# First full version of the two-layer graph-attention kernel with residual layer norm: hand-synchronised five-engine pipeline over 32 batches

A Trainium2 kernel in raw Bass, reviewed for correctness before it was run.

## The reference

~~~python
import numpy as np
import jax
import jax.numpy as jnp
def _softmax(x, axis=-1):
    return jax.nn.softmax(x, axis=axis)
def _gelu(x):
    return jax.nn.gelu(x, approximate=True)
def _silu(x):
    return jax.nn.silu(x)
def _sigmoid(x):
    return jax.nn.sigmoid(x)
def _layernorm(x, axis=-1, eps=1e-05):
    m = jnp.mean(x, axis=axis, keepdims=True)
    v = jnp.var(x, axis=axis, keepdims=True)
    return (x - m) / jnp.sqrt(v + eps)
def _scatter_add(tgt, idx, src, axis=0):
    return tgt.at[idx].add(src)
def _segment_sum(src, seg, n):
    return jax.ops.segment_sum(src, seg, n)
kernel_name = 'mk_adj_resnorm_d1_adj_r2_8bceb8'
def setup_inputs(seed: int=0):
    np.random.seed(seed)
    _w = jnp.asarray
    def _rec_inputs():
        import jax
        import jax.numpy as jnp
        _gk = jax.random.key(seed)
        x = -0.0004039 + 1 * jax.random.normal(jax.random.fold_in(_gk, 1), (32, 256, 384), jnp.float32)
        _a = jax.random.bernoulli(jax.random.fold_in(_gk, 2), 0.0625, (32, 256, 256))
        _af = _a.astype(jnp.float32)
        adj = _af
        return (x, adj)
    x, adj = _rec_inputs()
    def _L0_gnn_setup():
        import jax, jax.numpy as jnp
        import numpy as np
        B, S, H, L = (32, 256, 384, 2)
        def _layer_norm(z, a, b, eps=0.001):
            mu = jnp.mean(z, axis=-1, keepdims=True)
            sigma = jnp.std(z, axis=-1, keepdims=True, ddof=1)
            return (z - mu) / (sigma + eps) * a + b
        key = jax.random.key(seed)
        ks = jax.random.split(key, 6)
        hidden_state = jax.random.normal(ks[0], (B, S, H), dtype=jnp.float32)
        adjacency_matrix = (jax.random.uniform(ks[1], (B, S, S)) < 0.2).astype(jnp.float32)
        W_left = 0.05 * jax.random.normal(ks[2], (L, H, H), dtype=jnp.float32)
        W_right = 0.05 * jax.random.normal(ks[3], (L, H, H), dtype=jnp.float32)
        W_lin = 0.05 * jax.random.normal(ks[4], (L, H, H), dtype=jnp.float32)
        b_lin = jnp.zeros((L, H), dtype=jnp.float32)
        ln_a = jnp.ones((L, H), dtype=jnp.float32)
        ln_b = jnp.zeros((L, H), dtype=jnp.float32)
        return {'hidden_state': hidden_state, 'adjacency_matrix': adjacency_matrix, 'W_left': W_left, 'W_right': W_right, 'W_lin': W_lin, 'b_lin': b_lin, 'ln_a': ln_a, 'ln_b': ln_b}
    _L0_gnn_all = _L0_gnn_setup()
    _L0_gnn_in = {k: v for k, v in _L0_gnn_all.items() if k in ('W_left', 'W_right', 'W_lin', 'b_lin', 'ln_a', 'ln_b')}
    del _L0_gnn_all
    return {'x': x, 'adj': adj, 'L0_gnn_W_left': _L0_gnn_in['W_left'], 'L0_gnn_W_right': _L0_gnn_in['W_right'], 'L0_gnn_W_lin': _L0_gnn_in['W_lin'], 'L0_gnn_b_lin': _L0_gnn_in['b_lin'], 'L0_gnn_ln_a': _L0_gnn_in['ln_a'], 'L0_gnn_ln_b': _L0_gnn_in['ln_b']}
def reference(x, adj, L0_gnn_W_left, L0_gnn_W_right, L0_gnn_W_lin, L0_gnn_b_lin, L0_gnn_ln_a, L0_gnn_ln_b):
    import jax
    import jax.numpy as jnp
    def _L0_gnn_ref(hidden_state, adjacency_matrix, W_left, W_right, W_lin, b_lin, ln_a, ln_b):
        import jax, jax.numpy as jnp
        import numpy as np
        B, S, H, L = (32, 256, 384, 2)
        def _layer_norm(z, a, b, eps=0.001):
            mu = jnp.mean(z, axis=-1, keepdims=True)
            sigma = jnp.std(z, axis=-1, keepdims=True, ddof=1)
            return (z - mu) / (sigma + eps) * a + b
        temper = float(np.sqrt(H))
        adj = adjacency_matrix
        adj_tri = jnp.triu(adj, k=1)
        diag_mask = jnp.triu(adj, k=0) - adj_tri
        h = hidden_state
        for l in range(L):
            m_left = jnp.einsum('bsh,oh->bso', h, W_left[l])
            m_right = jnp.einsum('bsh,oh->bso', h, W_right[l])
            u_left = jnp.einsum('bih,bjh->bij', h, m_left) / temper
            u_right = jnp.einsum('bih,bjh->bij', h, m_right) / temper
            u = u_left * adj_tri + u_left * diag_mask + u_right * jnp.swapaxes(adj_tri, 1, 2)
            delta_exp_u = jnp.exp(u) * adj
            attention = delta_exp_u / (jnp.sum(delta_exp_u, axis=2, keepdims=True) + 1e-10)
            h_lin = jnp.einsum('bsh,oh->bso', h, W_lin[l]) + b_lin[l]
            ctx = jnp.matmul(attention, h_lin)
            h = jax.nn.relu(_layer_norm(ctx, ln_a[l], ln_b[l]))
        return h
    x = _layernorm(x + _L0_gnn_ref(x, adj, L0_gnn_W_left, L0_gnn_W_right, L0_gnn_W_lin, L0_gnn_b_lin, L0_gnn_ln_a, L0_gnn_ln_b), axis=-1)
    return x
_drawn_inputs = setup_inputs
def setup_inputs(seed=0):
    import zlib
    import numpy as np
    out = dict(_drawn_inputs(seed))
    spreads = {'L0_gnn_b_lin': (0.0, 0.1), 'L0_gnn_ln_a': (1.0, 0.2), 'L0_gnn_ln_b': (0.0, 0.1)}
    factors = {}
    for name, (base, spread) in spreads.items():
        noise = np.random.default_rng([zlib.crc32(name.encode()), seed]).standard_normal(out[name].shape)
        drawn = base * np.exp(spread * noise) if base else spread * noise
        out[name] = jnp.asarray(drawn.astype(out[name].dtype))
    for name, factor in factors.items():
        out[name] = (out[name] * factor).astype(out[name].dtype)
    return out
~~~

## The kernel

A first version; none has passed the check yet.

The kernel runs both attention layers and the closing residual layer norm for 32 batches, two batches interleaved, with every engine working on neighbouring slots of one software pipeline. Scores are built transposed, so the exponentials feed the context matmul directly. A pair of ones columns in `hl` yields the softmax denominator, which is folded into the layer-norm denominator. Each fp32 matmul is split into three float32r passes over high and low parts, and explicit semaphore counts derived from `Slot.done`, `done_batch` and `done_own` order all buffers.

~~~python
from contextlib import ExitStack
import concourse.bass as bass
from concourse import mybir
F32 = mybir.dt.float32
F32R = mybir.dt.float32r
ALU = mybir.AluOpType
ACT = mybir.ActivationFunctionType
P = 128
PAIR = 2
PHASES = 4
LN_EPS = 1e-3
SUM_EPS = 1e-10
OUT_EPS = 1e-5
PASSES = (("hi", "hi"), ("lo", "hi"), ("hi", "lo"))
class Slot:
    def __init__(self, pair, phase):
        self.pair, self.phase = pair, phase
        self.parity = phase % PAIR
        self.layer = phase // PAIR
        self.batch = pair * PAIR + self.parity
    def shift(self, d):
        return Slot(self.pair + (self.phase + d) // PHASES, (self.phase + d) % PHASES)
    def done(self, per_slot, k):
        n = self.pair * (PHASES * per_slot) + (self.phase * per_slot + k)
        return max(n, 0) if isinstance(n, int) else n
    def done_batch(self, per_batch, k):
        n = self.pair * (PAIR * per_batch) + (self.parity * per_batch + k)
        return max(n, 0) if isinstance(n, int) else n
    def done_own(self, per, k):
        n = self.pair * per + k
        return max(n, 0) if isinstance(n, int) else n
def build(nc, x, adj, w_left, w_right, w_lin, b_lin, ln_a, ln_b, out):
    B, S, H = x.shape
    L = w_left.shape[0]
    NS, NH = S // P, H // P
    assert S == 2 * P and H == 3 * P and L == 2 and B % PAIR == 0
    PAIRS = B // PAIR
    TEMPER = float(H) ** 0.5
    SCORES = 3 * P
    HL = H + 2
    DDOF = (H / (H - 1.0)) ** 0.5
    with ExitStack() as ctx:
        def sb(name, shape, dt=F32):
            return ctx.enter_context(nc.sbuf_tensor(name, shape, dt))
        def bank(name, shape):
            return ctx.enter_context(nc.psum_tensor(name, shape, F32))
        def sem(name):
            return ctx.enter_context(nc.semaphore(name))
        def parts(name, shape):
            return {"hi": sb(name + "_hi", shape, F32R), "lo": sb(name + "_lo", shape, F32R)}
        wr = parts("wr", [P, L, NH, H])
        wl = parts("wl", [P, L, NH, H])
        wt = parts("wt", [P, L, NH, H])
        w_stage = sb("w_stage", [P, 3, NH, H])
        b_row = sb("b_row", [P, L, H])
        a_row = sb("a_row", [P, H])
        c_row = sb("c_row", [P, H])
        a_col = sb("a_col", [P, NH])
        c_col = sb("c_col", [P, NH])
        ident = sb("ident", [P, P])
        half = sb("half", [P, NS])
        neg_half = sb("neg_half", [P, NS])
        x_stage = sb("x_stage", [P, PAIR, NS, H])
        x_res = sb("x_res", [P, PAIR, NS, H])
        adj_stage = sb("adj_stage", [P, PAIR, NS, S])
        mask = sb("mask", [P, PAIR, NS, SCORES])
        adj_t = sb("adj_t", [P, PAIR, NS, S])
        ht = parts("ht", [P, PAIR, NH, S])
        hl = parts("hl", [P, PAIR, NS, HL])
        y = sb("y", [P, PAIR, NS, H])
        h_full = sb("h_full", [P, NH, S])
        g = parts("g", [P, NH, 2 * S])
        hl_full = sb("hl_full", [P, NS, H])
        masked = sb("masked", [P, NS, SCORES])
        expd = sb("expd", [P, NS, S])
        p_full = sb("p_full", [P, NS, S])
        pt = parts("pt", [P, NS, S])
        z = sb("z", [P, NS, H])
        stats = sb("stats", [P, NS, 6])
        moments = sb("moments", [P, NS, 2])
        sum_eps = sb("sum_eps", [P, NS])
        std = sb("std", [P, NS])
        denom = sb("denom", [P, NS])
        inv_std = sb("inv_std", [P, NS])
        shift = sb("shift", [P, NS])
        out_stats = sb("out_stats", [P, NS, 6])
        out_moments = sb("out_moments", [P, NS, 2])
        out_var = sb("out_var", [P, NS])
        out_inv = sb("out_inv", [P, PAIR, NS])
        out_mean = sb("out_mean", [P, PAIR, NS])
        out_shift = sb("out_shift", [P, NS])
        proj = [bank(f"proj{c}", [P, 2 * S]) for c in range(NH)]
        score = [bank(f"score{j}", [P, 2 * S]) for j in range(NS)]
        ctx_ps = bank("ctx_ps", [P, NS, 2 * S])
        tr = bank("tr", [P, 2 * S])
        tr_bank = [tr[:, 0:S], ctx_ps[:, 0, 0:S], ctx_ps[:, 1, 0:S]]
        w_loaded = [[sem(f"w{l}{n}_loaded") for n in ("right", "left", "lin")] for l in range(L)]
        rows_loaded = sem("rows_loaded")
        x_loaded = [sem(f"x_loaded{p}") for p in range(PAIR)]
        adj_loaded = [sem(f"adj_loaded{p}") for p in range(PAIR)]
        x_copied = [sem(f"x_copied{p}") for p in range(PAIR)]
        stored = [sem(f"stored{p}") for p in range(PAIR)]
        consts_ready = sem("consts_ready")
        ident_filled = sem("ident_filled")
        ones_ready = sem("ones_ready")
        wt_done = sem("wt_done")
        w_hi_ready = sem("w_hi_ready")
        w_lo_ready = sem("w_lo_ready")
        transposed = sem("transposed")
        h_full_ready = sem("h_full_ready")
        ht_hi_ready = sem("ht_hi_ready")
        ht_lo_ready = sem("ht_lo_ready")
        g_done = sem("g_done")
        g_hi_ready = sem("g_hi_ready")
        g_lo_ready = sem("g_lo_ready")
        hl_done = sem("hl_done")
        hl_full_ready = sem("hl_full_ready")
        hl_hi_ready = sem("hl_hi_ready")
        hl_lo_ready = sem("hl_lo_ready")
        score_done = sem("score_done")
        masked_ready = sem("masked_ready")
        summed_ready = sem("summed_ready")
        exp_ready = sem("exp_ready")
        p_full_ready = sem("p_full_ready")
        p_hi_ready = sem("p_hi_ready")
        p_lo_ready = sem("p_lo_ready")
        ctx_done = sem("ctx_done")
        stats_ready = sem("stats_ready")
        moments_ready = sem("moments_ready")
        std_ready = sem("std_ready")
        denom_ready = sem("denom_ready")
        inv_ready = sem("inv_ready")
        shift_ready = sem("shift_ready")
        adj_done = sem("adj_done")
        adj_t_ready = sem("adj_t_ready")
        mask_ready = sem("mask_ready")
        z_ready = sem("z_ready")
        centred_ready = sem("centred_ready")
        scaled_ready = sem("scaled_ready")
        resid_ready = sem("resid_ready")
        out_stats_ready = sem("out_stats_ready")
        out_moments_ready = sem("out_moments_ready")
        out_var_ready = sem("out_var_ready")
        out_inv_ready = sem("out_inv_ready")
        out_shift_ready = sem("out_shift_ready")
        out_ready = sem("out_ready")
        def x_dram(b):
            return x[b].rearrange("(n p) h -> p n h", p=P)
        block = ctx.enter_context(nc.Block())
        def run_slots(eng, slot, first, last):
            first()
            for phase in (0, 1):
                slot(Slot(0, phase), at_start=(phase == 0), at_end=False)
            with eng.Fori(0, PAIRS - 1) as pair:
                for phase in (2, 3):
                    slot(Slot(pair, phase), at_start=False, at_end=False)
                for phase in (0, 1):
                    slot(Slot(pair + 1, phase), at_start=False, at_end=False)
            for phase in (2, 3):
                slot(Slot(PAIRS - 1, phase), at_start=False, at_end=(phase == 3))
            last()
        LAST = Slot(PAIRS - 1, PHASES - 1)
        @block.sync
        def _(sp):
            def load(b, parity):
                sp.dma_start(x_stage[:, parity], x_dram(b)).then_inc(x_loaded[parity], 16)
                sp.dma_start(adj_stage[:, parity],
                             adj[b].rearrange("(n p) j -> p n j", p=P)).then_inc(adj_loaded[parity], 16)
            def first():
                load(0, 0)
                for n, w in enumerate((w_right, w_left, w_lin)):
                    sp.dma_start(w_stage[:, n], w[0].rearrange("(k p) h -> p k h", p=P)).then_inc(w_loaded[0][n], 16)
                load(1, 1)
                sp.wait_ge(w_lo_ready, 5)
                for n, w in enumerate((w_right, w_left, w_lin)):
                    sp.dma_start(w_stage[:, n], w[1].rearrange("(k p) h -> p k h", p=P)).then_inc(w_loaded[1][n], 16)
            def slot(s, at_start, at_end):
                p = s.parity
                if s.layer == 0:
                    sp.wait_ge(x_loaded[p], s.done_own(16, 16))
                    sp.wait_ge(resid_ready, s.done_batch(NS, -NS))
                    sp.dma_start(x_res[:, p], x_stage[:, p]).then_inc(x_copied[p], 16)
                    if isinstance(s.pair, int) and s.pair == PAIRS - 1:
                        return
                    sp.wait_ge(x_copied[p], s.done_own(16, 16))
                    sp.wait_ge(transposed, s.done(NH, NH))
                    sp.wait_ge(mask_ready, s.done_batch(1, 1))
                    sp.dma_start(x_stage[:, p], x_dram(s.batch + PAIR)).then_inc(x_loaded[p], 16)
                    sp.dma_start(adj_stage[:, p],
                                 adj[s.batch + PAIR].rearrange("(n p) j -> p n j", p=P)).then_inc(adj_loaded[p], 16)
            def store(s):
                p = s.parity
                sp.wait_ge(out_ready, s.done_batch(NS, NS))
                sp.dma_start(out[s.batch].rearrange("(n p) h -> p n h", p=P), y[:, p]).then_inc(stored[p], 16)
            first()
            for phase in (0, 1):
                slot(Slot(0, phase), phase == 0, False)
            with sp.Fori(0, PAIRS - 2) as pair:
                for phase in (0, 1):
                    slot(Slot(pair + 1, phase), False, False)
                    store(Slot(pair, phase))
            for phase in (0, 1):
                slot(Slot(PAIRS - 1, phase), False, True)
                store(Slot(PAIRS - 2, phase))
            for phase in (0, 1):
                store(Slot(PAIRS - 1, phase))
            for p in range(PAIR):
                sp.wait_ge(stored[p], 16 * PAIRS)
        @block.tensor
        def _(pe):
            def transpose_lin(l):
                pe.wait_ge(w_loaded[l][2], 16)
                for k in range(NH):
                    if l:
                        pe.wait_ge(hl_full_ready if k < NS else g_lo_ready, k + 1)
                    for o in range(NH):
                        last = nc.tensor.transpose(proj[k][:, o * P:(o + 1) * P],
                                                   w_stage[:, 2, o, k * P:(k + 1) * P], ident[:, :])
                    last.then_inc(wt_done, 1)
            def transpose_h(s):
                if s.layer == 0:
                    pe.wait_ge(x_loaded[s.parity], s.done_own(16, 16))
                    pe.wait_ge(centred_ready, s.done_batch(NS, -NS))
                    src = x_stage[:, s.parity]
                else:
                    pe.wait_ge(z_ready, s.done_batch(NS, NS))
                    src = z
                for k in range(NH):
                    if k == 0:
                        pe.wait_ge(ht_lo_ready, s.done(NH, 1 - NH))
                    for i in range(NS):
                        last = nc.tensor.transpose(tr_bank[k][:, i * P:(i + 1) * P],
                                                   src[:, i, k * P:(k + 1) * P], ident[:, :])
                    last.then_inc(transposed, 1)
            def project(s, c):
                if c < NS:
                    pe.wait_ge(hl_full_ready, s.done(NS, c + 1 - NS))
                for w, at in ((wr, 0), (wl, S)):
                    for k in range(NH):
                        for n, (a, b) in enumerate(PASSES):
                            if c == 0 and at == 0 and n == 0:
                                pe.wait_ge(ht_hi_ready, s.done(NH, k + 1))
                            if c == 0 and at == 0 and n == 2:
                                pe.wait_ge(ht_lo_ready, s.done(NH, k + 1))
                            last = nc.tensor.matmul(proj[c][:, at:at + S],
                                                    w[a][:, s.layer, k, c * P:(c + 1) * P],
                                                    ht[b][:, s.parity, k, :],
                                                    start=(k == 0 and n == 0), stop=(k == NH - 1 and n == 2))
                last.then_inc(g_done, 1)
            def linear(s, i):
                pe.wait_ge(g_lo_ready, s.done(NH, i + 1))
                for k in range(NH):
                    for n, (a, b) in enumerate(PASSES):
                        last = nc.tensor.matmul(proj[i][:, 0:H], ht[a][:, s.parity, k, i * P:(i + 1) * P],
                                                wt[b][:, s.layer, k, :],
                                                start=(k == 0 and n == 0), stop=(k == NH - 1 and n == 2))
                last.then_inc(hl_done, 1)
            def scores(s, j):
                if j == 0:
                    pe.wait_ge(g_lo_ready, s.done(NH, NH))
                    pe.wait_ge(adj_t_ready, s.done_batch(1, 1))
                pe.wait_ge(masked_ready, s.done(NS, j + 1 - NS))
                for k in range(NH):
                    for n, (a, b) in enumerate(PASSES):
                        last = nc.tensor.matmul(score[j][:, 0:SCORES], ht[a][:, s.parity, k, j * P:(j + 1) * P],
                                                g[b][:, k, j * P:j * P + SCORES],
                                                start=(k == 0 and n == 0), stop=(k == NH - 1 and n == 2))
                last.then_inc(score_done, 1)
            def context(s, i):
                if i == 0:
                    pe.wait_ge(p_lo_ready, s.done(NS, NS))
                    pe.wait_ge(hl_lo_ready, s.done(NS, NS))
                    pe.wait_ge(ht_lo_ready, s.done(NH, 2 * NH))
                for j in range(NS):
                    q = i if j == 0 else 1 - i
                    for n, (a, b) in enumerate(PASSES):
                        wide = HL if b == "hi" else H
                        last = nc.tensor.matmul(ctx_ps[:, i, 0:wide], pt[a][:, j, q * P:(q + 1) * P],
                                                hl[b][:, s.parity, j, 0:wide],
                                                start=(j == 0 and n == 0), stop=(j == NS - 1 and n == 2))
                last.then_inc(ctx_done, 1)
            def transpose_adj(s):
                pe.wait_ge(adj_loaded[s.parity], s.done_own(16, 16))
                pe.wait_ge(masked_ready, s.done(NS, -NS - 1))
                for j in range(NS):
                    for n in range(NS):
                        i = n if j == 0 else 1 - n
                        last = nc.tensor.transpose(score[0][:, (2 * j + n) * P:(2 * j + n + 1) * P],
                                                   adj_stage[:, s.parity, i, j * P:(j + 1) * P], ident[:, :])
                last.then_inc(adj_done, 1)
            def slot(s, at_start, at_end):
                prev, nxt = s.shift(-1), s.shift(1)
                project(s, 0)
                project(s, 1)
                if not at_start:
                    context(prev, 0)
                    context(prev, 1)
                if not at_end and nxt.layer == 0:
                    transpose_adj(nxt)
                project(s, 2)
                for i in range(NS):
                    linear(s, i)
                if not at_end:
                    transpose_h(nxt)
                scores(s, 0)
                scores(s, 1)
                if at_start:
                    transpose_lin(1)
                    pe.wait_ge(w_lo_ready, 10)
            def first():
                pe.wait_ge(consts_ready, 1)
                pe.wait_ge(ones_ready, PAIR * NS)
                transpose_h(Slot(0, 0))
                transpose_adj(Slot(0, 0))
                transpose_lin(0)
                pe.wait_ge(w_lo_ready, 5)
            def last():
                for i in range(NS):
                    context(LAST, i)
            run_slots(pe, slot, first, last)
        @block.scalar
        def _(act):
            def prepare(l):
                for n, w in enumerate((wr, wl)):
                    act.wait_ge(w_loaded[l][n], 16)
                    nc.scalar.copy(w["hi"][:, l], w_stage[:, n]).then_inc(w_hi_ready, 1)
                for k in range(NH):
                    act.wait_ge(wt_done, NH * l + k + 1)
                    nc.scalar.copy(wt["hi"][:, l, k, :], proj[k][:, 0:H]).then_inc(w_hi_ready, 1)
            def take_h(s):
                act.wait_ge(score_done, s.done(NS, -NS))
                for k in range(NH):
                    act.wait_ge(transposed, s.done(NH, k + 1))
                    if s.layer == 0:
                        nc.scalar.copy(ht["hi"][:, s.parity, k, :], tr_bank[k]).then_inc(ht_hi_ready, 1)
                    else:
                        nc.scalar.activation(h_full[:, k, :], tr_bank[k], ACT.Relu, bias=c_col[:, k:k + 1],
                                             scale=a_col[:, k:k + 1]).then_inc(h_full_ready, 1)
            def take_g(s, c):
                act.wait_ge(g_done, s.done(NH, c + 1))
                act.wait_ge(score_done, s.done(NS, 0))
                nc.scalar.copy(g["hi"][:, c, :], proj[c][:, :]).then_inc(g_hi_ready, 1)
            def take_hl(s, i):
                act.wait_ge(hl_full_ready, s.done(NS, i + 1))
                act.wait_ge(ctx_done, s.done(NS, -NS))
                nc.scalar.copy(hl["hi"][:, s.parity, i, 0:H], hl_full[:, i, :]).then_inc(hl_hi_ready, 1)
            def exponent(s, j):
                act.wait_ge(summed_ready, s.done(NS, j + 1))
                act.wait_ge(p_full_ready, s.done(NS, j + 1 - NS))
                nc.scalar.activation(expd[:, j, :], masked[:, j, 0:S], ACT.Exp,
                                     scale=1.0 / TEMPER).then_inc(exp_ready, 1)
            def take_p(s, j):
                act.wait_ge(p_full_ready, s.done(NS, j + 1))
                act.wait_ge(ctx_done, s.done(NS, 0))
                nc.scalar.copy(pt["hi"][:, j, :], p_full[:, j, :]).then_inc(p_hi_ready, 1)
            def normalise(s):
                act.wait_ge(shift_ready, s.done(1, 1))
                act.wait_ge(transposed, s.done(NH, 2 * NH))
                for i in range(NS):
                    nc.scalar.activation(z[:, i, :], ctx_ps[:, i, 0:H], ACT.Identity, bias=shift[:, i:i + 1],
                                         scale=inv_std[:, i:i + 1]).then_inc(z_ready, 1)
            def finish(s):
                act.wait_ge(out_shift_ready, s.done_batch(1, 1))
                for i in range(NS):
                    nc.scalar.activation(y[:, s.parity, i, :], y[:, s.parity, i, :], ACT.Identity,
                                         bias=out_shift[:, i:i + 1],
                                         scale=out_inv[:, s.parity, i:i + 1]).then_inc(out_ready, 1)
            def take_adj(s):
                act.wait_ge(adj_done, s.done_batch(1, 1))
                act.wait_ge(p_full_ready, s.done(NS, -NS))
                nc.scalar.copy(adj_t[:, s.parity],
                               score[0][:, :].rearrange("p (j q) -> p j q", j=NS)).then_inc(adj_t_ready, 1)
            def slot(s, at_start, at_end):
                prev, before, nxt = s.shift(-1), s.shift(-2), s.shift(1)
                if not at_start:
                    exponent(prev, 1)
                    take_p(prev, 1)
                take_g(s, 0)
                take_g(s, 1)
                if not at_end and nxt.layer == 0:
                    take_adj(nxt)
                if not at_start and prev.layer == 0:
                    normalise(prev)
                take_g(s, 2)
                if before.layer == 1 and not (isinstance(s.pair, int) and s.pair == 0):
                    finish(before)
                for i in range(NS):
                    take_hl(s, i)
                if not at_end:
                    take_h(nxt)
                exponent(s, 0)
                take_p(s, 0)
                if at_start:
                    prepare(1)
            def first():
                act.dma_start(a_col[:, :], ln_a[0].rearrange("(k p) -> p k", p=P),
                              allow_slow_non_contiguous=True).then_inc(rows_loaded, 16)
                act.dma_start(c_col[:, :], ln_b[0].rearrange("(k p) -> p k", p=P),
                              allow_slow_non_contiguous=True).then_inc(rows_loaded, 16)
                for l in range(L):
                    act.dma_start(b_row[:, l, :], b_lin[l].partition_broadcast(P)).then_inc(rows_loaded, 16)
                act.dma_start(a_row[:, :], ln_a[1].partition_broadcast(P)).then_inc(rows_loaded, 16)
                act.dma_start(c_row[:, :], ln_b[1].partition_broadcast(P)).then_inc(rows_loaded, 16)
                take_h(Slot(0, 0))
                take_adj(Slot(0, 0))
                prepare(0)
                act.wait_ge(rows_loaded, 6 * 16)
            def last():
                exponent(LAST, 1)
                take_p(LAST, 1)
                finish(LAST.shift(-1))
                finish(LAST)
            run_slots(act, slot, first, last)
        @block.vector
        def _(dve):
            def prepare(l):
                for n, w in enumerate((wr, wl)):
                    dve.wait_ge(w_hi_ready, 5 * l + n + 1)
                    nc.vector.tensor_tensor(w["lo"][:, l], w_stage[:, n], w["hi"][:, l].bitcast(F32),
                                            ALU.subtract).then_inc(w_lo_ready, 1)
                for k in range(NH):
                    dve.wait_ge(w_hi_ready, 5 * l + k + 3)
                    nc.vector.tensor_tensor(wt["lo"][:, l, k, :], proj[k][:, 0:H], wt["hi"][:, l, k, :].bitcast(F32),
                                            ALU.subtract).then_inc(w_lo_ready, 1)
            def split_h(s):
                for k in range(NH):
                    hi, lo = (ht[a][:, s.parity, k, :] for a in ("hi", "lo"))
                    if s.layer == 1:
                        dve.wait_ge(h_full_ready, s.done_batch(NH, k + 1))
                        nc.vector.tensor_copy(hi, h_full[:, k, :]).then_inc(ht_hi_ready, 1)
                    dve.wait_ge(ht_hi_ready, s.done(NH, k + 1))
                    nc.vector.tensor_tensor(lo, h_full[:, k, :] if s.layer else tr_bank[k], hi.bitcast(F32),
                                            ALU.subtract).then_inc(ht_lo_ready, 1)
            def split_g(s, c):
                dve.wait_ge(g_hi_ready, s.done(NH, c + 1))
                nc.vector.tensor_tensor(g["lo"][:, c, :], proj[c][:, :], g["hi"][:, c, :].bitcast(F32),
                                        ALU.subtract).then_inc(g_lo_ready, 1)
            def add_bias(s, i):
                dve.wait_ge(hl_done, s.done(NS, i + 1))
                dve.wait_ge(hl_lo_ready, s.done(NS, i + 1 - NS))
                nc.vector.tensor_tensor(hl_full[:, i, :], proj[i][:, 0:H], b_row[:, s.layer, :],
                                        ALU.add).then_inc(hl_full_ready, 1)
            def mask_scores(s, j):
                dve.wait_ge(score_done, s.done(NS, j + 1))
                dve.wait_ge(mask_ready, s.done_batch(1, 1))
                dve.wait_ge(exp_ready, s.done(NS, j + 1 - NS))
                nc.vector.tensor_tensor(masked[:, j, :], score[j][:, 0:SCORES], mask[:, s.parity, j, :],
                                        ALU.mult).then_inc(masked_ready, 1)
                dve.wait_ge(masked_ready, s.done(NS, j + 1))
                nc.vector.tensor_tensor(masked[:, j, 0:P], masked[:, j, 0:P], masked[:, j, 2 * P:3 * P],
                                        ALU.add).then_inc(summed_ready, 1)
            def weigh(s, j):
                dve.wait_ge(exp_ready, s.done(NS, j + 1))
                nc.vector.tensor_tensor(p_full[:, j, :], expd[:, j, :], adj_t[:, s.parity, j, :],
                                        ALU.mult).then_inc(p_full_ready, 1)
                dve.wait_ge(p_hi_ready, s.done(NS, j + 1))
                nc.vector.tensor_tensor(pt["lo"][:, j, :], p_full[:, j, :], pt["hi"][:, j, :].bitcast(F32),
                                        ALU.subtract).then_inc(p_lo_ready, 1)
            def norm_scalars(s):
                for i in range(NS):
                    dve.wait_ge(ctx_done, s.done(NS, i + 1))
                    nc.vector.bn_stats(stats[:, i, :], ctx_ps[:, i, 0:H]).then_inc(stats_ready, 1)
                nc.vector.tensor_scalar(sum_eps[:, :], ctx_ps[:, :, H], LN_EPS, LN_EPS * SUM_EPS, ALU.mult,
                                        ALU.add).then_inc(moments_ready, 1)
                for i in range(NS):
                    dve.wait_ge(stats_ready, s.done(NS, i + 1))
                    nc.vector.bn_aggr(moments[:, i, :], stats[:, i, :]).then_inc(moments_ready, 1)
                dve.wait_ge(std_ready, s.done(1, 1))
                dve.wait_ge(moments_ready, s.done(3, 3))
                nc.vector.scalar_tensor_tensor(denom[:, :], std[:, :], DDOF, sum_eps[:, :], ALU.mult,
                                               ALU.add).then_inc(denom_ready, 1)
                dve.wait_ge(denom_ready, s.done(1, 1))
                nc.vector.reciprocal(inv_std[:, :], denom[:, :]).then_inc(inv_ready, 1)
                dve.wait_ge(inv_ready, s.done(1, 1))
                if s.layer == 0:
                    nc.vector.scalar_tensor_tensor(shift[:, :], moments[:, :, 0], -1.0, inv_std[:, :], ALU.mult,
                                                   ALU.mult).then_inc(shift_ready, 1)
                else:
                    nc.vector.scalar_tensor_tensor(shift[:, :], moments[:, :, 0], -1.0, inv_std[:, :], ALU.mult,
                                                   ALU.mult).then_inc(shift_ready, 1)
            def residual(s):
                dve.wait_ge(stored[s.parity], s.done_own(16, 0))
                for i in range(NS):
                    nc.vector.scalar_tensor_tensor(y[:, s.parity, i, :], ctx_ps[:, i, 0:H], moments[:, i, 0:1],
                                                   a_row[:, :], ALU.subtract, ALU.mult).then_inc(centred_ready, 1)
                for i in range(NS):
                    yi = y[:, s.parity, i, :]
                    dve.wait_ge(centred_ready, s.done_batch(NS, i + 1))
                    nc.vector.scalar_tensor_tensor(yi, yi, inv_std[:, i:i + 1], c_row[:, :], ALU.mult,
                                                   ALU.add).then_inc(scaled_ready, 1)
                dve.wait_ge(x_copied[s.parity], s.done_own(16, 16))
                for i in range(NS):
                    yi = y[:, s.parity, i, :]
                    dve.wait_ge(scaled_ready, s.done_batch(NS, i + 1))
                    nc.vector.scalar_tensor_tensor(yi, yi, 0.0, x_res[:, s.parity, i, :], ALU.max,
                                                   ALU.add).then_inc(resid_ready, 1)
                for i in range(NS):
                    dve.wait_ge(resid_ready, s.done_batch(NS, i + 1))
                    nc.vector.bn_stats(out_stats[:, i, :], y[:, s.parity, i, :]).then_inc(out_stats_ready, 1)
                for i in range(NS):
                    dve.wait_ge(out_stats_ready, s.done_batch(NS, i + 1))
                    nc.vector.bn_aggr(out_moments[:, i, :], out_stats[:, i, :]).then_inc(out_moments_ready, 1)
                dve.wait_ge(out_moments_ready, s.done_batch(NS, NS))
                dve.wait_ge(out_inv_ready, s.done_batch(1, 0))
                nc.vector.tensor_scalar(out_var[:, :], out_moments[:, :, 1], OUT_EPS, None,
                                        ALU.add).then_inc(out_var_ready, 1)
                nc.vector.tensor_copy(out_mean[:, s.parity, :], out_moments[:, :, 0]).then_inc(out_var_ready, 1)
            def out_scalars(s):
                dve.wait_ge(out_inv_ready, s.done_batch(1, 1))
                dve.wait_ge(out_ready, s.done_batch(NS, 0))
                nc.vector.scalar_tensor_tensor(out_shift[:, :], out_mean[:, s.parity, :], -1.0,
                                               out_inv[:, s.parity, :], ALU.mult,
                                               ALU.mult).then_inc(out_shift_ready, 1)
            def slot(s, at_start, at_end):
                prev, before, nxt = s.shift(-1), s.shift(-2), s.shift(1)
                if not at_start:
                    mask_scores(prev, 1)
                    weigh(prev, 1)
                split_g(s, 0)
                split_g(s, 1)
                if before.layer == 1 and not (isinstance(s.pair, int) and s.pair == 0):
                    out_scalars(before)
                if not at_start:
                    norm_scalars(prev)
                    if prev.layer == 1:
                        residual(prev)
                split_g(s, 2)
                for i in range(NS):
                    add_bias(s, i)
                if not at_end:
                    split_h(nxt)
                mask_scores(s, 0)
                weigh(s, 0)
                if at_start:
                    prepare(1)
            def first():
                ones = [hl["hi"][:, p, i, H:HL].bitcast(F32) for p in range(PAIR) for i in range(NS)]
                for t in ones:
                    nc.vector.memset(t, 1.0).then_inc(ones_ready, 1)
                split_h(Slot(0, 0))
                prepare(0)
                dve.wait_ge(rows_loaded, 6 * 16)
            def last():
                mask_scores(LAST, 1)
                weigh(LAST, 1)
                out_scalars(LAST.shift(-1))
                norm_scalars(LAST)
                residual(LAST)
                out_scalars(LAST)
            run_slots(dve, slot, first, last)
        @block.gpsimd
        def _(pool):
            def deviation(s):
                pool.wait_ge(moments_ready, s.done(3, 3))
                pool.wait_ge(denom_ready, s.done(1, 0))
                nc.gpsimd.tensor_tensor(std[:, :], moments[:, :, 1], half[:, :], ALU.pow).then_inc(std_ready, 1)
            def out_deviation(s):
                pool.wait_ge(out_var_ready, s.done_batch(2, 2))
                nc.gpsimd.tensor_tensor(out_inv[:, s.parity, :], out_var[:, :], neg_half[:, :],
                                        ALU.pow).then_inc(out_inv_ready, 1)
            def split_hl(s, i):
                pool.wait_ge(hl_hi_ready, s.done(NS, i + 1))
                nc.gpsimd.tensor_tensor(hl["lo"][:, s.parity, i, 0:H], hl_full[:, i, :],
                                        hl["hi"][:, s.parity, i, 0:H].bitcast(F32),
                                        ALU.subtract).then_inc(hl_lo_ready, 1)
            def make_mask(s):
                m, a, at = mask[:, s.parity], adj_stage[:, s.parity], adj_t[:, s.parity]
                pool.wait_ge(adj_t_ready, s.done_batch(1, 1))
                pool.wait_ge(masked_ready, s.done(NS, -NS))
                for j in range(NS):
                    nc.gpsimd.affine_select(out=m[:, j, 0:P], in_=a[:, j, j * P:(j + 1) * P], pattern=[[1, P]],
                                            compare_op=ALU.is_gt, fill=0.0, base=0, channel_multiplier=-1)
                    nc.gpsimd.affine_select(out=m[:, j, 2 * P:3 * P], in_=at[:, j, 0:P], pattern=[[-1, P]],
                                            compare_op=ALU.is_ge, fill=0.0, base=0, channel_multiplier=1)
                nc.gpsimd.tensor_copy(m[:, 0, P:2 * P], a[:, 0, P:2 * P])
                nc.gpsimd.tensor_copy(m[:, 1, P:2 * P], at[:, 1, P:2 * P]).then_inc(mask_ready, 1)
            def slot(s, at_start, at_end):
                prev, nxt = s.shift(-1), s.shift(1)
                if not at_start:
                    deviation(prev)
                if not at_end and nxt.layer == 0:
                    make_mask(nxt)
                for i in range(NS):
                    split_hl(s, i)
                if not at_start and prev.layer == 1:
                    out_deviation(prev)
            def first():
                nc.gpsimd.memset(half[:, :], 0.5)
                nc.gpsimd.memset(neg_half[:, :], -0.5)
                nc.gpsimd.memset(ident[:, :], 1.0).then_inc(ident_filled, 1)
                pool.wait_ge(ident_filled, 1)
                nc.gpsimd.affine_select(out=ident[:, :], in_=ident[:, :], pattern=[[-1, P]], compare_op=ALU.is_equal,
                                        fill=0.0, base=0, channel_multiplier=1).then_inc(consts_ready, 1)
                make_mask(Slot(0, 0))
            def last():
                deviation(LAST)
                out_deviation(LAST)
            run_slots(pool, slot, first, last)
_INS = ["x", "adj", "L0_gnn_W_left", "L0_gnn_W_right", "L0_gnn_W_lin", "L0_gnn_b_lin", "L0_gnn_ln_a", "L0_gnn_ln_b"]
def kernel(**inputs):
    import numpy as _np
    import concourse.bacc as _bacc
    from concourse import mybir as _mybir
    from concourse.bass_utils import run_bass_kernel_spmd as _run
    nc = _bacc.Bacc("TRN2", target_bir_lowering=False, num_devices=1)
    arrays, args = {}, []
    for name in _INS:
        a = _np.ascontiguousarray(inputs[name])
        arrays[f"in_{name}"] = a
        args.append(nc.dram_tensor(f"in_{name}", a.shape, _mybir.dt.from_np(a.dtype), kind="ExternalInput").ap())
    out = nc.dram_tensor("out_0", inputs["x"].shape, _mybir.dt.float32, kind="ExternalOutput").ap()
    build(nc, *args, out)
    r = _run(nc, [arrays], core_ids=[0])
    return r.results[0]["out_0"]
~~~

## The check

The check is the build for the chip, then a run in the instruction-level simulator with its race detector on. The run must end, and the outputs must be finite and agree with the reference within bounds. The ways it can end:

A. it passes
B. a data race: two accesses to the same memory (SBUF, PSUM or DRAM) that nothing orders, a PSUM bank conflict among them
C. a semaphore race: a wait that different increments can meet, or an increment or clear that is not ordered with a wait and can change what the wait sees
D. deadlock or hang: instructions wait on each other for ever, whether the build finds the cycle, the simulator stops, or the run times out
E. NaN or inf turns up in an output or on the way
F. wrong values: finite, but they differ from the reference by more than the check allows
G. a read of memory that was never written or still holds another tile's data, or an access out of bounds
H. the build refuses the kernel: no space, an operand or instruction that the hardware rules do not allow, or a check of the builder such as low-precision accumulation
I. the chip stops the program with an error

## The review, before the run

**Size and space.** SBUF comes to about 166 KB per partition. PSUM is exactly eight banks: three `proj`, two `score`, two in `ctx_ps`, one `tr`. About 59 semaphores are used. All fit.

**Layout and algebra.** `score[q, t]` equals `u[t, q]`. The right/left column windows `j * P:j * P + SCORES` match the three mask blocks, and the swapped block order of `adj_t` for j = 1 matches `q = i if j == 0 else 1 - i`. Folding the row sum into `denom` is exact: `std`, the square root of the bn variance, is scaled by `DDOF`, and `sum_eps` carries 1e-3·(s + 1e-10). Safe.

**PSUM reuse.**
- `proj[0..1]` go from `project` to `linear` on `g_lo_ready`, and to the next `project` on `hl_full_ready`. `proj[2]` is covered by the `g_lo_ready` wait in `scores`.
- `ctx_ps` doubles as transpose space. `transpose_h` waits for `z_ready` (layer 1) or `centred_ready` (layer 0). With b = 2·pair the latter is 4·pair − 2, which is batch b − 2, the correct one.
- `score[0]` is shared with `transpose_adj(nxt)`. The wait `pe.wait_ge(adj_t_ready, s.done_batch(1, 1))` names the current batch, not the next. ACT issues `take_adj(nxt)` before `take_g(s, 2)`, though, and `scores` waits for the third `g_lo_ready`, so the read is ordered by that chain.
- Two start groups share one `proj` bank in sequence. The Trainium skill's page "PSUM — Partial Sum Buffer" says a start clears written-bits and not data, so the finished first half survives.

**SBUF reuse.** `ht` waits for `score_done` of slot n − 2. `g` waits for `score_done` of n − 1, `pt` for `ctx_done` of n − 1, and `hl` for `ctx_done` of n − 2. `mask`, `adj_t`, `x_res`, `y`, `out_inv`, `z` and `shift` all close the same way. Same-engine read-after-write on DVE has explicit waits (`masked_ready`, `stats_ready`, `inv_ready`).

**Shared semaphore.** `ht_hi_ready` is raised by ACT in layer 0 and by DVE in layer 1. `project` waits for all of slot n before the transposes of n + 1, so the increments are ordered.

**Uninitialised reads.** The ones columns of `hl["hi"]` are filled, and `wide` keeps the low pass inside 0:H. Safe.

**Build risk.** The ones columns are written through `bitcast(F32)` and read as float32r. A builder rule on float32r producers could object. `pow` on GpSimd is a smaller doubt.

**Pipeline ends, the place of least trust.** `context` contains `pe.wait_ge(ht_lo_ready, s.done(NH, 2 * NH))`. Called as `context(prev, ...)` from slot n + 1, it asks for 3n + 6, which is every low split of slot n + 1. That is right for freeing the `ctx_ps` banks used as `tr_bank[1]` and `tr_bank[2]`.

The PE `last()` also calls `context(LAST, i)`. There B = 32, PAIRS = 16, and LAST is slot 15·4 + 3 = 63. The wait asks for 63·3 + 6 = 195.

`ht_lo_ready` is raised only in `split_h`, three times per call. `split_h` runs once in DVE `first()` and then under `if not at_end: split_h(nxt)`, which is 63 of the 64 slots. The total is 64·3 = 192. No slot 64 exists to supply the other three.

PE therefore stops before the last context matmuls. DVE waits in `norm_scalars(LAST)` on `ctx_done`, GpSimd on `moments_ready`, ACT in `finish(LAST)` on `out_shift_ready`, and SP in the last `store` on `out_ready`. Nothing can raise any of them.

The similar wait `act.wait_ge(transposed, s.done(NH, 2 * NH))` in `normalise` is called only for layer 0, where a next slot always exists.

The earlier trips, including `transpose_lin(1)` and the SP loop, show no cycle. The run should reach the tail unless the build or the race detector stops it sooner.

Chances: A 1%, B 5%, C 2%, D 80%, E 2%, F 2%, G 1%, H 6%, I 1%.

Forecast: D

## The result

The version deadlocked.

~~~text
DeadlockException: Deadlock detected!
simulate(): machine quiescent with 36 timeline(s) still parked — deadlock:
  core 0 I-1330: parked on DeviceAcquire { device: Engine { engine: PE, component: WAIT_STAGE }, role: OTHER, parts: DeviceParts { mask: 65535, mode: 0 } }
  core 0 I-1330: parked on SemWait { wait: SyncWait { sync_type: semaphore, id: 124, ant_name: Some("ht_lo_ready"), wait_mode: sem_ge_imm, wait_value: Some(195), wait_reg: None }, receive_overhead_ns: 29 }
  core 0 I-1331: parked on DeviceAcquire { device: Engine { engine: PE, component: WAIT_STAGE }, role: OTHER, parts: DeviceParts { mask: 65535, mode: 0 } }
  core 0 I-1332: parked on DeviceAcquire { device: Engine { engine: PE, component: WAIT_STAGE }, role: OTHER, parts: DeviceParts { mask: 65535, mode: 0 } }
  core 0 I-1333: parked on DeviceAcquire { device: Engine { engine: PE, component: WAIT_STAGE }, role: OTHER, parts: DeviceParts { mask: 65535, mode: 0 } }
  core 0 I-1334: parked on DeviceAcquire { device: Engine { engine: PE, component: WAIT_STAGE }, role: OTHER, parts: DeviceParts { mask: 65535, mode: 0 } }
  core 0 I-1335: parked on DeviceAcquire { device: Engine { engine: PE, component: WAIT_STAGE }, role: OTHER, parts: DeviceParts { mask: 65535, mode: 0 } }
  core 0 I-1336: parked on DeviceAcquire { device: Engine { engine: PE, component: WAIT_STAGE }, role: OTHER, parts: DeviceParts { mask: 65535, mode: 0 } }
  core 0 I-1337: parked on DeviceAcquire { device: Engine { engine: PE, component: WAIT_STAGE }, role: OTHER, parts: DeviceParts { mask: 65535, mode: 0 } }
  core 0 I-1774: parked on SemWait { wait: SyncWait { sync_type: semaphore, id: 157, ant_name: Some("out_shift_ready"), wait_mode: sem_ge_imm, wait_value: Some(32), wait_reg: None }, receive_overhead_ns: 8 }
  core 0 I-1775: parked on DeviceAcquire { device: Engine { engine: Activation, component: WAIT_STAGE }, role: OTHER, parts: DeviceParts { mask: 65535, mode: 0 } }
  core 0 I-177: parked on SemWait { wait: SyncWait { sync_type: semaphore, id: 158, ant_name: Some("out_ready"), wait_mode: sem_ge_imm, wait_value: Some(64), wait_reg: None }, receive_overhead_ns: 0 }
  core 0 I-2444: parked on SemWait { wait: SyncWait { sync_type: semaphore, id: 139, ant_name: Some("ctx_done"), wait_mode: sem_ge_imm, wait_value: Some(127), wait_reg: None }, receive_overhead_ns: 7 }
  core 0 I-2446: parked on DeviceA
~~~

## The repair

A later version passed the same check. Against the failing version:

~~~diff
--- before.py
+++ after.py
@@ -58,6 +58,8 @@
         a_col = sb("a_col", [P, NH])
         c_col = sb("c_col", [P, NH])
         ident = sb("ident", [P, P])
+        later = sb("later", [P, NS, P])
+        not_later = sb("not_later", [P, NS, P])
         half = sb("half", [P, NS])
         neg_half = sb("neg_half", [P, NS])
         x_stage = sb("x_stage", [P, PAIR, NS, H])
@@ -144,8 +146,14 @@
         out_inv_ready = sem("out_inv_ready")
         out_shift_ready = sem("out_shift_ready")
         out_ready = sem("out_ready")
-        def x_dram(b):
-            return x[b].rearrange("(n p) h -> p n h", p=P)
+        def element(dram, b):
+            size = dram.shape[1] * dram.shape[2]
+            flat = dram.rearrange("b s h -> (b s h)")[bass.ds(b * size, size)]
+            return flat.rearrange("(n p h) -> p n h", p=P, h=dram.shape[2])
+        def ahead(eng, dram, b, *counts):
+            for value in (b * (dram.shape[1] * dram.shape[2] * 4), *counts):
+                if not isinstance(value, int):
+                    eng.to_reg(value)
         block = ctx.enter_context(nc.Block())
         def run_slots(eng, slot, first, last):
             first()
@@ -163,9 +171,8 @@
         @block.sync
         def _(sp):
             def load(b, parity):
-                sp.dma_start(x_stage[:, parity], x_dram(b)).then_inc(x_loaded[parity], 16)
-                sp.dma_start(adj_stage[:, parity],
-                             adj[b].rearrange("(n p) j -> p n j", p=P)).then_inc(adj_loaded[parity], 16)
+                sp.dma_start(x_stage[:, parity], element(x, b)).then_inc(x_loaded[parity], 16)
+                sp.dma_start(adj_stage[:, parity], element(adj, b)).then_inc(adj_loaded[parity], 16)
             def first():
                 load(0, 0)
                 for n, w in enumerate((w_right, w_left, w_lin)):
@@ -177,21 +184,25 @@
             def slot(s, at_start, at_end):
                 p = s.parity
                 if s.layer == 0:
+                    if not at_end:
+                        ahead(sp, x, s.batch + PAIR, s.done_own(16, 16), s.done_batch(NS, -NS),
+                              s.done(NH, NH), s.done_batch(1, 1))
+                        ahead(sp, adj, s.batch + PAIR)
                     sp.wait_ge(x_loaded[p], s.done_own(16, 16))
                     sp.wait_ge(resid_ready, s.done_batch(NS, -NS))
                     sp.dma_start(x_res[:, p], x_stage[:, p]).then_inc(x_copied[p], 16)
-                    if isinstance(s.pair, int) and s.pair == PAIRS - 1:
+                    if at_end:
                         return
                     sp.wait_ge(x_copied[p], s.done_own(16, 16))
                     sp.wait_ge(transposed, s.done(NH, NH))
                     sp.wait_ge(mask_ready, s.done_batch(1, 1))
-                    sp.dma_start(x_stage[:, p], x_dram(s.batch + PAIR)).then_inc(x_loaded[p], 16)
-                    sp.dma_start(adj_stage[:, p],
-                                 adj[s.batch + PAIR].rearrange("(n p) j -> p n j", p=P)).then_inc(adj_loaded[p], 16)
+                    sp.dma_start(x_stage[:, p], element(x, s.batch + PAIR)).then_inc(x_loaded[p], 16)
+                    sp.dma_start(adj_stage[:, p], element(adj, s.batch + PAIR)).then_inc(adj_loaded[p], 16)
             def store(s):
                 p = s.parity
+                ahead(sp, out, s.batch, s.done_batch(NS, NS))
                 sp.wait_ge(out_ready, s.done_batch(NS, NS))
-                sp.dma_start(out[s.batch].rearrange("(n p) h -> p n h", p=P), y[:, p]).then_inc(stored[p], 16)
+                sp.dma_start(element(out, s.batch), y[:, p]).then_inc(stored[p], 16)
             first()
             for phase in (0, 1):
                 slot(Slot(0, phase), phase == 0, False)
@@ -270,7 +281,8 @@
                 if i == 0:
                     pe.wait_ge(p_lo_ready, s.done(NS, NS))
                     pe.wait_ge(hl_lo_ready, s.done(NS, NS))
-                    pe.wait_ge(ht_lo_ready, s.done(NH, 2 * NH))
+                    if s is not LAST:
+                        pe.wait_ge(ht_lo_ready, s.done(NH, 2 * NH))
                 for j in range(NS):
                     q = i if j == 0 else 1 - i
                     for n, (a, b) in enumerate(PASSES):
@@ -460,10 +472,10 @@
                 for i in range(NS):
                     dve.wait_ge(ctx_done, s.done(NS, i + 1))
                     nc.vector.bn_stats(stats[:, i, :], ctx_ps[:, i, 0:H]).then_inc(stats_ready, 1)
+                dve.wait_ge(stats_ready, s.done(NS, NS))
                 nc.vector.tensor_scalar(sum_eps[:, :], ctx_ps[:, :, H], LN_EPS, LN_EPS * SUM_EPS, ALU.mult,
                                         ALU.add).then_inc(moments_ready, 1)
                 for i in range(NS):
-                    dve.wait_ge(stats_ready, s.done(NS, i + 1))
                     nc.vector.bn_aggr(moments[:, i, :], stats[:, i, :]).then_inc(moments_ready, 1)
                 dve.wait_ge(std_ready, s.done(1, 1))
                 dve.wait_ge(moments_ready, s.done(3, 3))
@@ -497,8 +509,9 @@
                 for i in range(NS):
                     dve.wait_ge(resid_ready, s.done_batch(NS, i + 1))
                     nc.vector.bn_stats(out_stats[:, i, :], y[:, s.parity, i, :]).then_inc(out_stats_ready, 1)
-                for i in range(NS):
-                    dve.wait_ge(out_stats_ready, s.done_batch(NS, i + 1))
+                dve.wait_ge(out_stats_ready, s.done_batch(NS, NS))
+            def out_variance(s):
+                for i in range(NS):
                     nc.vector.bn_aggr(out_moments[:, i, :], out_stats[:, i, :]).then_inc(out_moments_ready, 1)
                 dve.wait_ge(out_moments_ready, s.done_batch(NS, NS))
                 dve.wait_ge(out_inv_ready, s.done_batch(1, 0))
@@ -525,6 +538,8 @@
                     if prev.layer == 1:
                         residual(prev)
                 split_g(s, 2)
+                if not at_start and prev.layer == 1:
+                    out_variance(prev)
                 for i in range(NS):
                     add_bias(s, i)
                 if not at_end:
@@ -546,6 +561,7 @@
                 out_scalars(LAST.shift(-1))
                 norm_scalars(LAST)
                 residual(LAST)
+                out_variance(LAST)
                 out_scalars(LAST)
             run_slots(dve, slot, first, last)
         @block.gpsimd
@@ -567,11 +583,9 @@
                 m, a, at = mask[:, s.parity], adj_stage[:, s.parity], adj_t[:, s.parity]
                 pool.wait_ge(adj_t_ready, s.done_batch(1, 1))
                 pool.wait_ge(masked_ready, s.done(NS, -NS))
-                for j in range(NS):
-                    nc.gpsimd.affine_select(out=m[:, j, 0:P], in_=a[:, j, j * P:(j + 1) * P], pattern=[[1, P]],
-                                            compare_op=ALU.is_gt, fill=0.0, base=0, channel_multiplier=-1)
-                    nc.gpsimd.affine_select(out=m[:, j, 2 * P:3 * P], in_=at[:, j, 0:P], pattern=[[-1, P]],
-                                            compare_op=ALU.is_ge, fill=0.0, base=0, channel_multiplier=1)
+                diagonal = a.rearrange("p n (m q) -> p (n m) q", q=P)[:, 0::NS + 1, :]
+                nc.gpsimd.tensor_tensor(m[:, :, 0:P], diagonal, later[:, :, :], ALU.mult)
+                nc.gpsimd.tensor_tensor(m[:, :, 2 * P:3 * P], at[:, :, 0:P], not_later[:, :, :], ALU.mult)
                 nc.gpsimd.tensor_copy(m[:, 0, P:2 * P], a[:, 0, P:2 * P])
                 nc.gpsimd.tensor_copy(m[:, 1, P:2 * P], at[:, 1, P:2 * P]).then_inc(mask_ready, 1)
             def slot(s, at_start, at_end):
@@ -591,6 +605,17 @@
                 pool.wait_ge(ident_filled, 1)
                 nc.gpsimd.affine_select(out=ident[:, :], in_=ident[:, :], pattern=[[-1, P]], compare_op=ALU.is_equal,
                                         fill=0.0, base=0, channel_multiplier=1).then_inc(consts_ready, 1)
+                nc.gpsimd.memset(later[:, :, :], 1.0).then_inc(ident_filled, 1)
+                nc.gpsimd.memset(not_later[:, :, :], 1.0).then_inc(ident_filled, 1)
+                pool.wait_ge(ident_filled, 3)
+                for j in range(NS):
+                    nc.gpsimd.affine_select(out=later[:, j, :], in_=later[:, j, :], pattern=[[1, P]],
+                                            compare_op=ALU.is_gt, fill=0.0, base=0,
+                                            channel_multiplier=-1).then_inc(consts_ready, 1)
+                    nc.gpsimd.affine_select(out=not_later[:, j, :], in_=not_later[:, j, :], pattern=[[-1, P]],
+                                            compare_op=ALU.is_ge, fill=0.0, base=0,
+                                            channel_multiplier=1).then_inc(consts_ready, 1)
+                pool.wait_ge(consts_ready, 1 + 2 * NS)
                 make_mask(Slot(0, 0))
             def last():
                 deviation(LAST)
~~~

## Which parts matter

Each of these was run through the same check:

- only the part of the repair at lines 463 to 466 (from `nc.vector.tensor_scalar(sum_eps[:, :], ctx_ps[:, :, H], LN_EPS, LN_EPS`) of the failing version: deadlocked, as before
- only the part of the repair at lines 500 to 528 (from `for i in range(NS):`) of the failing version: deadlocked, as before
- the repair without its part at lines 463 to 466 (from `nc.vector.tensor_scalar(sum_eps[:, :], ctx_ps[:, :, H], LN_EPS, LN_EPS`) of the failing version: passed the check
- the repair without its part at lines 549 to 594 (from `out_scalars(LAST)`) of the failing version: deadlocked, as before

## Why

**The fault.** `context` holds a wait that is right for every slot except the last: `pe.wait_ge(ht_lo_ready, s.done(NH, 2 * NH))`.

For slot n, counted as `pair * PHASES + phase`, the wait asks for 3n + 6. That covers the three low splits of every slot up to n + 1. The extra slot is deliberate. `transpose_h(nxt)` uses `ctx_ps` as `tr_bank[1]` and `tr_bank[2]`, so PE must not write a context there until the transposes of slot n + 1 have been consumed.

**The shortfall.** PE's `last()` calls `context(LAST, i)`. With B = 32, PAIRS is 16 and `LAST` is slot 15·4 + 3 = 63. The wait at i = 0 therefore asks for 63·3 + 6 = 195.

`ht_lo_ready` is raised only in `split_h`, three times per call. DVE calls it for slot 0 in `first()`, then under `if not at_end:` as `split_h(nxt)` for slots 1 to 63. That is 64·3 = 192 increments.

**Code order.** In DVE's stream the last `split_h(nxt)` belongs to slot 62, before slot 63 and before DVE's `last()`. In PE's stream the failing wait is in `last()`, after slot 63. No line left in DVE's stream raises the semaphore, so the wait has no holder that could release it; the count is three short.

**The message.**
- PE is parked on `ht_lo_ready` at 195.
- DVE reaches `norm_scalars(LAST)` and waits for `ctx_done` at 63·2 + 1 = 127.
- ACT waits in `finish(LAST)` for `out_shift_ready` at 15·2 + 2 = 32.
- SP waits in the last `store` for `out_ready` at 15·4 + 4 = 64.

All four values stand in the log. The log as printed is cut off and names no Pool wait.

**The repair.** `if s is not LAST:` around the wait removes the impossible request. By the code it is a cure. `context` for slot 62 already waited for 62·3 + 6 = 192, so every transpose result had been taken. DVE's reads of `ctx_ps` for slot 62 come before `weigh(LAST, 1)` in DVE order, and the `p_lo_ready` wait of `context(LAST, 0)` covers that call.

**The rest.** These lines leave the count alone:
- the `element` and `ahead` address code in SP
- the merged `stats_ready` wait
- the `out_variance` split
- the mask built from `later` and `not_later`

The merged wait is shown to be unneeded for this check, since the repair without it passed. That part alone, or the part at 500 to 528 alone, deadlocked, as expected with the 195 still requested.

The repair without lines 549 to 594 also deadlocked, but that does not tie those lines to the original fault. That part holds `out_variance(LAST)`, which the split at 500 to 528 makes necessary. Without it `out_var_ready` reaches 31·2 = 62, while `out_deviation(LAST)` asks for 15·4 + 4 = 64. This reading comes from the code; that run's log is not shown.

**Not settled.** No run applies the guard alone or removes only the guard. The guard as the smallest repair is not run.

## On a chip

The fault would hang a chip too, because the semaphore count is fixed by the program and three increments do not exist on any timing. The Trainium skill's page "Debugging Trainium Hangs" lists unsatisfiable semaphore waits as a cause of kernel hangs and describes the execute timing out. No chip run is shown.

## The review in hindsight

The review named the fault and the letter. The step that decided it was evaluating the wait at the pipeline's end: "The wait asks for 63·3 + 6 = 195", set against "The total is 64·3 = 192."

It got there by counting calls of `split_h` under `if not at_end: split_h(nxt)` instead of accepting that the wait is correct in the steady state. It also checked the sibling wait in `normalise` and saw that layer 0 always has a next slot.

The places it predicted for DVE, ACT and SP match the log's `ctx_done`, `out_shift_ready` and `out_ready`. Its prediction for GpSimd on `moments_ready` cannot be confirmed from the truncated log. The float32r and `pow` build doubts did not come true: the failing version reached the simulator, and the diff leaves those lines alone in the version that passed. There is no real flaw in the deciding argument.

## What to carry to other kernels

In a hand-counted pipeline, evaluate every wait that refers to a later slot at the final slot, and compare it with the total number of increments the producer ever issues. Where a guard such as `if not at_end` skips increments on the producer, each wait that would ask for them needs a matching guard or a lower count, and whatever ordering that wait gave must be checked again without it. When a step is split off and called from the loop, as with `out_variance`, check that the epilogue calls it too.
